# A change to a kernel

A Trainium2 kernel in Tile for eight cores. Each change is traced through the code before it is run; then its result is given, and at the end why.

## The reference

~~~python
import numpy as np
import jax
import jax.numpy as jnp
def _softmax(x, axis=-1):
    return jax.nn.softmax(x, axis=axis)
def _gelu(x):
    return jax.nn.gelu(x, approximate=True)
def _silu(x):
    return jax.nn.silu(x)
def _sigmoid(x):
    return jax.nn.sigmoid(x)
def _layernorm(x, axis=-1, eps=1e-05):
    m = jnp.mean(x, axis=axis, keepdims=True)
    v = jnp.var(x, axis=axis, keepdims=True)
    return (x - m) / jnp.sqrt(v + eps)
def _scatter_add(tgt, idx, src, axis=0):
    return tgt.at[idx].add(src)
def _segment_sum(src, seg, n):
    return jax.ops.segment_sum(src, seg, n)
kernel_name = 'mk_seq_postln_d1_jaxref_r4_3f31a7'
def setup_float32(seed: int=0):
    np.random.seed(seed)
    _w = jnp.asarray
    def _L0_attn_setup():
        import math
        import jax, jax.numpy as jnp
        import numpy as np
        NUM_HEADS = 32
        HIDDEN = 1024
        HEAD_DIM = HIDDEN // NUM_HEADS
        NEG_INF = -1e+30
        def _alibi_slopes(n: int) -> jnp.ndarray:
            cp2 = 2 ** math.floor(math.log2(n))
            base = 2.0 ** (-2.0 ** (-(math.log2(cp2) - 3)))
            slopes = base ** np.arange(1, cp2 + 1, dtype=np.float64)
            if cp2 != n:
                extra_base = 2.0 ** (-2.0 ** (-(math.log2(2 * cp2) - 3)))
                rem = min(cp2, n - cp2)
                extra = extra_base ** np.arange(1, 1 + 2 * rem, 2, dtype=np.float64)
                slopes = np.concatenate([slopes, extra])
            return jnp.asarray(slopes, dtype=jnp.float32)
        key = jax.random.key(0)
        k1, k2, k3 = jax.random.split(key, 3)
        B, S = (2, 512)
        hidden_states = jax.random.normal(k1, (B, S, HIDDEN), dtype=jnp.float32)
        Wqkv = jax.random.normal(k2, (HIDDEN, NUM_HEADS * HEAD_DIM + 2 * HEAD_DIM), dtype=jnp.float32) * 0.02
        Wo = jax.random.normal(k3, (HIDDEN, HIDDEN), dtype=jnp.float32) * 0.02
        return {'hidden_states': hidden_states, 'Wqkv': Wqkv, 'Wo': Wo}
    _L0_attn_in = _L0_attn_setup()
    def _L0_ffn_setup():
        import jax, jax.numpy as jnp
        import numpy as np
        GROUP_SIZE = 128
        QMAX = 7.0
        QMIN = -8.0
        def quantize_dequantize(w):
            out_f, in_f = w.shape
            wg = w.reshape(out_f, in_f // GROUP_SIZE, GROUP_SIZE)
            absmax = jnp.max(jnp.abs(wg), axis=-1, keepdims=True)
            scale = absmax / QMAX
            safe_scale = jnp.where(scale > 0, scale, 1.0)
            q = jnp.clip(jnp.round(wg / safe_scale), QMIN, QMAX)
            wq = q * scale
            return wq.reshape(out_f, in_f)
        key = jax.random.key(0)
        k1, k2, k3 = jax.random.split(key, 3)
        B, S, D_IN, D_OUT = (4, 512, 1024, 1024)
        x = jax.random.normal(k1, (B, S, D_IN), dtype=jnp.float32)
        weight = jax.random.normal(k2, (D_OUT, D_IN), dtype=jnp.float32) * 0.02
        bias = jax.random.normal(k3, (D_OUT,), dtype=jnp.float32) * 0.02
        return {'x': x, 'weight': weight, 'bias': bias}
    _L0_ffn_in = _L0_ffn_setup()
    _d = {'L0_attn_hidden_states': _L0_attn_in['hidden_states'], 'L0_attn_Wqkv': _L0_attn_in['Wqkv'], 'L0_attn_Wo': _L0_attn_in['Wo'], 'L0_ffn_weight': _L0_ffn_in['weight'], 'L0_ffn_bias': _L0_ffn_in['bias']}
    _x0 = _d['L0_attn_hidden_states']
    _d['L0_attn_hidden_states'] = jax.random.normal(jax.random.fold_in(jax.random.key(0), 1), (4, 1024, 1024), dtype=_x0.dtype)
    del _x0
    return _d
def reference_float32(L0_attn_hidden_states, L0_attn_Wqkv, L0_attn_Wo, L0_ffn_weight, L0_ffn_bias):
    def _L0_attn_ref(hidden_states, Wqkv, Wo):
        import math
        import jax, jax.numpy as jnp
        import numpy as np
        NUM_HEADS = 32
        HIDDEN = 1024
        HEAD_DIM = HIDDEN // NUM_HEADS
        NEG_INF = -1e+30
        def _alibi_slopes(n: int) -> jnp.ndarray:
            cp2 = 2 ** math.floor(math.log2(n))
            base = 2.0 ** (-2.0 ** (-(math.log2(cp2) - 3)))
            slopes = base ** np.arange(1, cp2 + 1, dtype=np.float64)
            if cp2 != n:
                extra_base = 2.0 ** (-2.0 ** (-(math.log2(2 * cp2) - 3)))
                rem = min(cp2, n - cp2)
                extra = extra_base ** np.arange(1, 1 + 2 * rem, 2, dtype=np.float64)
                slopes = np.concatenate([slopes, extra])
            return jnp.asarray(slopes, dtype=jnp.float32)
        B, S, H = hidden_states.shape
        nH, d = (NUM_HEADS, HEAD_DIM)
        scale = d ** (-0.5)
        qkv = hidden_states @ Wqkv
        q = qkv[..., :nH * d].reshape(B, S, nH, d)
        k = qkv[..., nH * d:nH * d + d]
        v = qkv[..., nH * d + d:]
        scores = jnp.einsum('bqhd,bkd->bhqk', q, k) * scale
        pos_q = jnp.arange(S)[:, None]
        pos_k = jnp.arange(S)[None, :]
        slopes = _alibi_slopes(nH)
        alibi = slopes[:, None, None] * (pos_k - pos_q).astype(jnp.float32)
        causal = pos_k <= pos_q
        scores = jnp.where(causal[None, None], scores + alibi[None], NEG_INF)
        probs = jax.nn.softmax(scores, axis=-1)
        attn = jnp.einsum('bhqk,bkd->bqhd', probs, v).reshape(B, S, H)
        return attn @ Wo
    def _L0_ffn_ref(x, weight, bias):
        import jax, jax.numpy as jnp
        import numpy as np
        GROUP_SIZE = 128
        QMAX = 7.0
        QMIN = -8.0
        def quantize_dequantize(w):
            out_f, in_f = w.shape
            wg = w.reshape(out_f, in_f // GROUP_SIZE, GROUP_SIZE)
            absmax = jnp.max(jnp.abs(wg), axis=-1, keepdims=True)
            scale = absmax / QMAX
            safe_scale = jnp.where(scale > 0, scale, 1.0)
            q = jnp.clip(jnp.round(wg / safe_scale), QMIN, QMAX)
            wq = q * scale
            return wq.reshape(out_f, in_f)
        w_q = quantize_dequantize(weight)
        w = weight + jax.lax.stop_gradient(w_q - weight)
        return jnp.einsum('bsd,od->bso', x, w) + bias
    x = L0_attn_hidden_states
    x = _layernorm(x + _L0_attn_ref(x, L0_attn_Wqkv, L0_attn_Wo), axis=-1)
    x = _layernorm(x + _L0_ffn_ref(x, L0_ffn_weight, L0_ffn_bias), axis=-1)
    return x
_drawn_inputs = setup_float32
def setup_float32(seed=0):
    import zlib
    import numpy as np
    out = dict(_drawn_inputs(seed))
    spreads = {}
    factors = {'L0_ffn_bias': 3.407}
    for name, (base, spread) in spreads.items():
        noise = np.random.default_rng([zlib.crc32(name.encode()), seed]).standard_normal(out[name].shape)
        drawn = base * np.exp(spread * noise) if base else spread * noise
        out[name] = jnp.asarray(drawn.astype(out[name].dtype))
    for name, factor in factors.items():
        out[name] = (out[name] * factor).astype(out[name].dtype)
    return out
def setup_inputs():
    return {k: jnp.asarray(v).astype(jnp.bfloat16) for k, v in setup_float32(0).items()}
def reference(**inputs):
    out = reference_float32(**{k: v.astype(jnp.float32) for k, v in inputs.items()})
    return jax.tree.map(lambda v: v.astype(jnp.bfloat16), out)
~~~

## The kernel

This version passes the check below. Parts that the changes do not touch are left out, as marked.

~~~python
import math
import ml_dtypes
import numpy as np
import concourse.bass as bass
from concourse import mybir
from concourse.libnrt import PhysicalAddress, get_dma_mask_from_physical, logical_to_physical_core_id
AF = mybir.ActivationFunctionType
ALU = mybir.AluOpType
AX = mybir.AxisListType
ET = mybir.EngineType
BF = mybir.dt.bfloat16
F32 = mybir.dt.float32
I32 = mybir.dt.int32
H = 1024
NHEAD = 32
D = 32
EPS = 1e-5
MAGIC = 12582912.0
NAUG = 1
NREL = 3
TINY = 1e-37
def input_shard_spec():
    return {}
def _slopes():
    base = 2.0 ** (-(2.0 ** (-(math.log2(NHEAD) - 3))))
    return base ** np.arange(1, NHEAD + 1, dtype=np.float64)
def _split(v, n):
    out, rem = [], np.asarray(v, np.float64)
    for _ in range(n):
        p = rem.astype(np.float32).astype(ml_dtypes.bfloat16)
        out.append(p)
        rem = rem - p.astype(np.float64)
    return out
def _tables():
# ... lines 35 to 65 left out
    for par in range(2):
# ... lines 67 to 69 left out
        w = np.exp(s[None, None, 4 * NAUG:4 * NREL] * (k[:, :, None] - 896.0))
        er[par] = np.where(w < TINY, 0.0, w)
    gt = np.full((2, 128, 4, NHEAD), 1e-8, np.float32)
    for par in range(2):
# ... lines 74 to 78 left out
def _distance():
    p = np.arange(128)[:, None]
    return (np.arange(2048)[None, :] - 1024 - p).astype(np.float32)
def _exact(tc, ins, out, dist_d, id_d):
# ... lines 83 to 91 left out
    ):
        ident = wp.tile([128, 128], BF, name="x_id")
        nc.sync.dma_start(out=ident[:], in_=id_d[:, :])
        wq = wp.tile([128, 8, H + 64], BF, name="x_wq")
        nc.sync.dma_start(out=wq[:], in_=wqkv[:, :].rearrange("(t p) n -> p t n", p=128))
        wos = wp.tile([128, 8, H], BF, name="x_wo")
        nc.sync.dma_start(out=wos[:], in_=wo[:, :].rearrange("(t p) n -> p t n", p=128))
        bb = wp.tile([128, H], BF, name="x_bb")
        nc.sync.dma_start(out=bb[:], in_=bias[None, :].broadcast_to([128, H]))
        dist = wp.tile([128, 2048], F32, name="x_dist")
        nc.sync.dma_start(out=dist[:], in_=dist_d[:, :])
        neg = wp.tile([128, 2048], F32, name="x_neg")
        nc.vector.tensor_scalar(out=neg[:], in0=dist[:], scalar1=0.0, scalar2=-1e30, op0=ALU.is_gt, op1=ALU.mult)
        epst = wp.tile([128, 1], F32, name="x_eps")
        nc.vector.memset(epst[:], EPS)
        wall = wp.tile([128, 8, H], BF, name="x_wall")
        wk4 = wp.tile([128, 8, 4, 32], BF, name="x_wk4")
        nc.vector.tensor_copy(wk4[:], wq[:, :, None, H:H + 32].broadcast_to([128, 8, 4, 32]))
        def transpose8(dst, src):
            tp = pg.tile([128, 8, 128], BF, name="x_tp", tag="g")
            for t in range(8):
                nc.tensor.transpose(tp[:, t, :], src[:, 128 * t:128 * t + 128], ident[:])
            nc.vector.tensor_copy(dst, tp[:])
        for o in range(8):
            w = wk.tile([128, 8, 128], BF, name="x_w")
            nc.sync.dma_start(out=w[:], in_=wf[128 * o:128 * o + 128, :].rearrange("p (g i) -> p g i", g=8))
            sc = wk.tile([128, 8], F32, name="x_sc")
            nc.vector.tensor_reduce(out=sc[:], in_=w[:], axis=AX.X, op=ALU.max, apply_absolute_value=True)
            nc.vector.tensor_scalar(out=sc[:], in0=sc[:], scalar1=1.0 / 7.0, scalar2=None, op0=ALU.mult)
            sf = wk.tile([128, 8], F32, name="x_sf")
# ... lines 122 to 124 left out
            wd = wk.tile([128, 8, 128], F32, name="x_wd", tag="x_f32")
# ... lines 126 to 130 left out
        xT = wp.tile([128, 8, H], BF, name="x_xT")
        kT = wp.tile([128, H], BF, name="x_kT")
        v = wp.tile([128, 8, 32], BF, name="x_v")
        qT = wp.tile([128, 8, 128], BF, name="x_qT")
        def norm(r):
            bs = wk.tile([128, 2, 6], F32, name="x_bs")
            for hh in range(2):
                nc.vector.bn_stats(bs[:, hh, :], r[:, 512 * hh:512 * hh + 512])
            ag = wk.tile([128, 2], F32, name="x_ag")
            nc.vector.bn_aggr(ag[:], bs[:].rearrange("p a b -> p (a b)"))
            rs = wk.tile([128, 1], F32, name="x_rs")
            nc.scalar.activation(rs[:], ag[:, 1:2], AF.Sqrt, bias=epst[:, 0:1])
            nc.vector.reciprocal(rs[:], rs[:])
            nc.vector.tensor_scalar(out=r[:], in0=r[:], scalar1=ag[:, 0:1], scalar2=rs[:, 0:1], op0=ALU.subtract, op1=ALU.mult)
        with tc.For_i(0, 4, 1) as b:
            xt = wk.tile([128, H], BF, name="x_xt")
# ... lines 147 to 149 left out
            for hh in range(2):
                kp = pg.tile([128, 512], F32, name="x_kp", tag="g")
# ... lines 152 to 154 left out
            for kb in range(8):
                vp = pg.tile([128, 32], F32, name="x_vp", tag="g")
# ... lines 157 to 159 left out
            with tc.For_i(0, 1024, 128) as q0:
                xc = wk.tile([128, H], BF, name="x_xc")
                nc.sync.dma_start(out=xc[:], in_=x[bass.ds(b, 1), bass.ds(q0, 128), :])
                xcT = wk.tile([128, 8, 128], BF, name="x_xcT")
                transpose8(xcT[:], xc)
                for g in range(8):
                    qp = pg.tile([128, 128], F32, name="x_qp", tag="g")
# ... lines 167 to 169 left out
                dq = wk.tile([128, H], F32, name="x_dq")
                nc.vector.tensor_copy(dq[:], dist[:, bass.ds(1024 - q0, H)])
                nq = wk.tile([128, H], F32, name="x_nq")
                nc.vector.tensor_copy(nq[:], neg[:, bass.ds(1024 - q0, H)])
                at = wk.tile([128, H], BF, name="x_at")
                for h in range(NHEAD):
                    g, r = divmod(h, 4)
                    sl = slice(32 * r, 32 * r + 32)
                    sp = ps.tile([128, 2, 512], F32, name="x_s")
                    for hh in range(2):
                        nc.tensor.matmul(sp[:, hh, :], qT[sl, g, :], kT[sl, 512 * hh:512 * hh + 512], start=True, stop=True)
                    s = wk.tile([128, H], F32, name="x_s32", tag="x_f32")
                    nc.vector.scalar_tensor_tensor(out=s[:], in0=dq[:], scalar=float(slope[h]), in1=sp[:].rearrange("p a b -> p (a b)"), op0=ALU.mult, op1=ALU.add)
                    nc.vector.tensor_tensor(out=s[:], in0=s[:], in1=nq[:], op=ALU.add)
                    m = wk.tile([128, 3], F32, name="x_m")
                    nc.vector.tensor_reduce(out=m[:, 0:1], in_=s[:], axis=AX.X, op=ALU.max)
                    nc.vector.tensor_scalar(out=m[:, 1:2], in0=m[:, 0:1], scalar1=-1.0, scalar2=None, op0=ALU.mult)
                    e = wk.tile([128, H], BF, name="x_e")
                    nc.scalar.activation(e[:], s[:], AF.Exp, bias=m[:, 1:2], accum_out=m[:, 2:3])
                    eT = wk.tile([128, 8, 128], BF, name="x_eT")
                    transpose8(eT[:], e)
                    op = pg.tile([128, 32], F32, name="x_o", tag="g")
# ... lines 192 to 195 left out
                aT = wk.tile([128, 8, 128], BF, name="x_aT")
                transpose8(aT[:], at)
                r = wk.tile([128, H], F32, name="x_r")
                for hh in range(2):
                    rp = pg.tile([128, 512], F32, name="x_rp", tag="g")
# ... lines 201 to 204 left out
                y = wk.tile([128, H], BF, name="x_y")
                nc.vector.tensor_copy(y[:], r[:])
                transpose8(xcT[:], y)
                for hh in range(2):
                    up = pg.tile([128, 512], F32, name="x_up", tag="g")
# ... lines 210 to 217 left out
def kernel(tc, ins, outs):
# ... lines 219 to 233 left out
    SC = D ** -0.5
# ... lines 235 to 241 left out
    ):
        xo = [wp.tile([128, H], BF, name=f"xo{j}") for j in range(4)]
        xv = x.rearrange("b (c two) h -> b c two h", two=2)
        wkv = wp.tile([128, 8, 64], BF, name="wkv")
        wq = wp.tile([128, 8, H], BF, name="wq")
        wos = wp.tile([128, 8, H], BF, name="wos")
        ident = wp.tile([128, 128], BF, name="ident")
        ptab = wp.tile([128, 256], BF, name="ptab")
        am = wp.tile([128, NAUG, 512], BF, name="am")
        NG, NR = NHEAD - 4 * NREL, 4 * (NREL - NAUG)
        ew = wp.tile([128, 8 * (NG + NR)], F32, name="ew")
        eh = ew[:, 0:8 * NG].rearrange("p (k h) -> p k h", k=8)
        er = ew[:, 8 * NG:].rearrange("p (k h) -> p k h", k=8)
        rcz = wp.tile([128, 4, NR, 2], F32, name="rcz")
        vh = wp.tile([128, 8, NG, 33], BF, name="vh")
        sel = wp.tile([128, 8], F32, name="sel")
        wsh = wk.tile([128, 8, 128], BF, name="wsh", tag="rq")
        bb = wp.tile([128, H], BF, name="bb")
# ... lines 260 to 272 left out
        ones = wp.tile([128, 1], BF, name="ones")
        nc.vector.memset(ones[:], 1.0 / H)
        epst = wp.tile([128, 1], F32, name="epst")
        nc.vector.memset(epst[:], EPS)
        dum = wp.tile([128, 1], F32, name="dum")
        nc.vector.memset(dum[:], 1.0)
        nc.scalar.activation(dum[:], dum[:], AF.Exp)
        def rsqrt(y, v):
            e = nc.gpsimd
            yi, t = y.bitcast(I32), wk.tile([128, 2], F32, name="nwt", bufs=3)
            e.tensor_scalar(out=yi, in0=v.bitcast(I32), scalar1=-0.5, scalar2=float(0x5F3759DF), op0=ALU.mult, op1=ALU.add)
            e.tensor_scalar(out=t[:, 1:2], in0=v, scalar1=-0.5, scalar2=None, op0=ALU.mult)
            for _ in range(2):
                e.tensor_scalar(out=t[:, 0:1], in0=y, scalar1=y, scalar2=t[:, 1:2], op0=ALU.mult, op1=ALU.mult)
                e.tensor_scalar(out=y, in0=t[:, 0:1], scalar1=1.5, scalar2=y, op0=ALU.add, op1=ALU.mult)
        gt = wp.tile([128, 128], F32, name="gt")
        rcs = wp.tile([128, 4, NHEAD], F32, name="rcs")
        flags = wp.tile([128, 8, 16], BF, name="flags")
        mine = wp.tile([128, 16], BF, name="mine")
        nc.gpsimd.memset(mine[:], 0.0)
        one = wp.tile([128, 1], BF, name="one")
        nc.gpsimd.memset(one[:], 1.0)
        c128 = wp.tile([128, 1], F32, name="c128")
        nc.gpsimd.memset(c128[:], 128.0)
        vv = wp.tile([128, 8, 32], BF, name="vv")
        krv = wk.tile([128, 8, 64], BF, name="krv", tag="rT")
        wall = wp.tile([128, 8, 8, 128], BF, name="wall")
        every = [wp.tile([128, 8, H], BF, name=f"every{j}") for j in range(4)]
        fin = xo
        xT = wp.tile([128, 8, 512], BF, name="xT")
        kt = wp.tile([128, 8, 128], BF, name="kt")
        va = wp.tile([128, 8, 33], BF, name="va")
        qt = [wp.tile([128, 512], BF, name=f"qt{g}") for g in range(8)]
        NP = 3
        pt = [wp.tile([128, 4, H], BF, name=f"pt{i}") for i in range(NP)]
# ... lines 308 to 310 left out
        with tc.collective(replica_groups=[list(range(8))], shared_outs=[krv[:], vv[:], wall[:], flags[:]] + [e[:] for e in every], sems=29) as cc, tc.manual_schedule(engines={ET.PE, ET.DVE, ET.Activation}):
            k_sem, w_sem, v_sem = cc.sems[0], cc.sems[1], cc.sems[6]
            wz = wk.tile([128, 512], BF, name="wz", tag="at")
            nc.vector.memset(wz[:], 0.0)
            wps = pss.tile([128, 512], F32, name="wps", tag="s")
            for i in range(8):
                nc.tensor.matmul(wps[:], wz[:, 0:128], wz[:], start=True, stop=True)
            wk4 = wk.tile([128, 8, 4, 32], BF, name="wk4", tag="aT")
            nc.vector.tensor_copy(wk4[:], wkv[:, :, None, 0:32].broadcast_to([128, 8, 4, 32]))
            kvp = [pss.tile([128, 256], F32, name=f"kvp{i}", tag="s") for i in range(2)]
            def kvproj(j):
                for t in range(8):
                    nc.tensor.matmul(kvp[j // 2][:, 128 * (j % 2):128 * (j % 2) + 128], wk4[:, t, :, :].rearrange("p a b -> p (a b)"), xT[:, t, 128 * j:128 * j + 128], start=(j % 2 == 0 and t == 0), stop=(t == 7), skip_group_check=True)
            def vproj():
                for kb in range(8):
                    for t in range(8):
                        nc.tensor.matmul(vps[:, kb, :], xT[:, t, 64 * kb:64 * kb + 64], wkv[:, t, 32:64], start=(kb == 0 and t == 0), stop=(t == 7), skip_group_check=True)
            kto = wk.tile([128, 8, 64], BF, name="kto", tag="rT")
            def keys(b0, b1):
                nc.vector.tensor_scalar(out=kto[:, b0:b1, :], in0=kvp[b0 // 4][:].rearrange("p (a b) -> p a b", a=4), scalar1=SC, scalar2=None, op0=ALU.mult)
            for j in range(4):
                tp = psg.tile([128, 8, 128], BF, name="tp", tag="gen")
                tp2 = tp if j < 3 else pss.tile([128, 8, 128], BF, name="tp2", tag="s")
# ... lines 334 to 346 left out
            qp0 = psg.tile([128, 128], F32, name="qp0", tag="gen")
# ... lines 348 to 350 left out
            vps = psg.tile([64, 8, 32], F32, name="vps", tag="gen")
# ... lines 352 to 364 left out
            def vr(j, kb):
                if j == 3:
                    a, o = xo[kb // 3], 34 * NR * (kb % 3)
                    return a[:, o:o + 34 * NR]
                t, o = (kb, 256 + 34 * NR) if j == 1 else (kb + 6, 256) if j == 0 else (kb, 256)
                return wq[:, t, o:o + 34 * NR]
            def vrel(j, kb, n):
                if j == 3:
                    o = xo[kb // 3][:, 0:34 * NR * n].rearrange("p (b x) -> p b x", b=n)
                else:
                    t, c = (kb, 256 + 34 * NR) if j == 1 else (kb + 6, 256) if j == 0 else (kb, 256)
                    o = wq[:, t:t + n, c:c + 34 * NR]
                o = o.rearrange("p b (h d) -> p b h d", h=NR)
                e = kb + 6 - 2 * j
                nc.gpsimd.tensor_tensor(out=o[:, :, :, 0:33], in0=va[:, kb:kb + n, None, :].broadcast_to([128, n, NR, 33]), in1=er[:, e:e + n, :, None].broadcast_to([128, n, NR, 33]), op=ALU.mult)
                nc.gpsimd.memset(o[:, :, :, 33:34], 1.0)
            for kb, n in ((0, 3), (3, 3), (6, 2)):
                vrel(3, kb, n)
            def vweights(j, g, r, kb):
                if g < NAUG:
                    return va[:, kb, :]
                if g < NREL:
                    h = 4 * (g - NAUG) + r
                    return vr(j, kb)[:, 34 * h:34 * h + 34]
                return vh[:, kb, 4 * (g - NREL) + r, :]
# ... lines 390 to 396 left out
            def qproj(g, c0, c1):
                st = {}
                def piece(t0, t1):
                    if t0 == 0:
                        st["qp"] = psg.tile([128, c1 - c0], F32, name="qp", tag="gen")
                    for t in range(t0, t1):
                        nc.tensor.matmul(st["qp"][:], wq[:, t, 128 * g:128 * g + 128], xT[:, t, c0:c1], start=(t == 0), stop=(t == 7))
                    if t1 == 8:
                        nc.vector.tensor_copy(qt[g][:, c0:c1], st["qp"][:])
                return lambda: piece(0, 4), lambda: piece(4, 8)
            def vheads(g):
                h0 = 4 * (g - NREL)
                nc.gpsimd.tensor_tensor(out=vh[:, :, h0:h0 + 4, :], in0=va[:, :, None, :].broadcast_to([128, 8, 4, 33]), in1=eh[:, :, h0:h0 + 4, None].broadcast_to([128, 8, 4, 33]), op=ALU.mult)
            def wprep():
                amx = wk.tile([128, 8], F32, name="amx", bufs=1)
                scl = wk.tile([128, 8], F32, name="scl", bufs=1)
                saf = wk.tile([128, 8], F32, name="saf", bufs=1)
                wf32 = wk.tile([128, 8, 128], F32, name="wf32", tag="u")
                ws = wk.tile([128, 2], F32, name="ws", bufs=1)
                idw = wk.tile([128, 8, 128], F32, name="idw", tag="u")
                wc = wk.tile([128, 8, 128], BF, name="wc", tag="aT")
                wT = wk.tile([128, H], BF, name="wT", tag="rT")
# ... lines 419 to 423 left out
                def scales():
                    nc.gpsimd.tensor_tensor(out=wf32[:], in0=wsh[:], in1=saf[:, :, None].broadcast_to([128, 8, 128]), op=ALU.mult)
                def rounds():
                    nc.vector.tensor_scalar(out=wf32[:], in0=wf32[:], scalar1=MAGIC, scalar2=MAGIC, op0=ALU.add, op1=ALU.subtract)
                def clips():
                    nc.vector.tensor_scalar(out=wf32[:], in0=wf32[:], scalar1=7.0, scalar2=-8.0, op0=ALU.min, op1=ALU.max)
                    nc.gpsimd.tensor_tensor(out=wf32[:], in0=wf32[:], in1=scl[:, :, None].broadcast_to([128, 8, 128]), op=ALU.mult)
                    nc.gpsimd.tensor_tensor(out=idw[:], in0=ident[:, None, :].broadcast_to([128, 8, 128]), in1=sel[:, :, None].broadcast_to([128, 8, 128]), op=ALU.mult)
                def sums(h):
                    nc.vector.tensor_reduce(out=ws[:, h:h + 1], in_=wf32[:, 4 * h:4 * h + 4, :], axis=AX.XY, op=ALU.add)
                    if h:
                        nc.vector.tensor_scalar(out=ws[:, 0:1], in0=ws[:, 0:1], scalar1=ws[:, 1:2], scalar2=1.0, op0=ALU.add, op1=ALU.add)
                        nc.vector.tensor_scalar(out=ws[:, 0:1], in0=ws[:, 0:1], scalar1=-1.0 / H, scalar2=None, op0=ALU.mult)
                def centre(h):
                    sl = slice(4 * h, 4 * h + 4)
                    nc.vector.scalar_tensor_tensor(out=wc[:, sl, :], in0=wf32[:, sl, :], scalar=ws[:, 0:1], in1=idw[:, sl, :], op0=ALU.add, op1=ALU.add)
                def share():
                    wtp = psg.tile([128, 8, 128], BF, name="wtp", tag="gen")
                    for t in range(8):
                        nc.tensor.transpose(wtp[:, t, :], wc[:, t, :], ident[:])
                    nc.vector.tensor_copy(wT[:], wtp[:].rearrange("p a b -> p (a b)"))
                    inc = cc.remote_dma_broadcast_einops(wall[:].rearrange("p r i o -> p r (i o)"), wT[:], remote_sem=w_sem, repeat="R p f -> S p R f")
                    cc.wait_inc(w_sem, inc, acquire=[wall[:]])
                return scales, rounds, clips, lambda: sums(0), lambda: sums(1), lambda: centre(0), lambda: centre(1), share
            npt = [0]
            def attention(j, g, at):
                P = pt[npt[0] % NP]
# ... lines 451 to 460 left out
                def scores(u, col):
                    n = sum(b[2] for b in u)
                    sp = [pss.tile([128, 2, 512], F32, name="sp", tag="s") for _ in range(2)]
# ... lines 464 to 469 left out
                            for r in range(4):
                                nc.tensor.matmul(sp[r // 2][:, r % 2, o:o + w], ptab[32 * r:32 * r + 5, 128:256], am[32 * r:32 * r + 5, g, c - 64 * kb:c - 64 * kb + w], start=False, stop=True, skip_group_check=True)
                        o += w
                    for a in range(2):
                        nc.scalar.activation(P[:, 2 * a:2 * a + 2, col:col + n], sp[a][:, :, 0:n], AF.Exp)
                nb = len(blocks)
                st = {}
                def pvs(b0, b1):
                    if b0 == 0:
                        st["t"] = psg.tile([128, 280], F32, name="pv", tag="gen")
                    pv = st["t"][:, 0:136].rearrange("p (r d) -> p r d", r=4)
                    for r in range(4):
                        for bi in range(b0, b1):
                            kb = blocks[bi][0]
                            mv = vweights(j, g, r, kb)
                            nc.tensor.matmul(pv[:, r, 0:34 if NAUG <= g < NREL else 33], P[:, r, 128 * bi:128 * bi + 128], mv, start=(r == 0 and bi == 0), stop=(bi == nb - 1), skip_group_check=True)
                    if b1 == nb:
                        while hooks:
                            hooks.pop(0)(st["t"][:, 272:274])
                        if NAUG <= g < NREL:
                            rz = rcz[:, j, 4 * (g - NAUG):4 * (g - NAUG) + 4, :]
                            nc.vector.reciprocal(rz, pv[:, :, 32:34])
                            rc = rz[:, :, 0:1]
                        else:
                            rc = rcs[:, j, 4 * g:4 * g + 4].rearrange("p (r o) -> p r o", o=1)
                            nc.vector.reciprocal(rc, pv[:, :, 32:33])
                        nc.vector.tensor_tensor(out=at[:, g, :].rearrange("p (r d) -> p r d", r=4), in0=pv[:, :, 0:32], in1=rc.broadcast_to([128, 4, 32]), op=ALU.mult)
                def mask():
                    nc.vector.tensor_tensor(out=P[:, :, 64:192], in0=P[:, :, 64:192], in1=ptab[:, None, 0:128].broadcast_to([128, 4, 128]), op=ALU.mult)
                steps, col, b0 = [], 64, 0
                for u in units:
                    steps.append((lambda u=u, col=col: scores(u, col), mask if b0 == 0 else None, lambda b0=b0, b1=b0 + len(u): pvs(b0, b1)))
                    col += sum(b[2] for b in u)
                    b0 += len(u)
                return steps, P
            def attention20(g, at):
                P = pt[npt[0] % NP]
                npt[0] += 1
                if g < NP:
                    nc.gpsimd.memset(P[:, :, 256:320], 0.0)
                Pv = P[:].rearrange("p h (s c) -> p h s c", c=256)
                st = {}
                def pieces(blocks):
                    sp = [pss.tile([128, 2, 512], F32, name="sp", tag="s") for _ in range(2)]
                    o = 0
                    for j, kb, c0, w in blocks:
                        c = 128 * j + c0
                        for r in range(4):
                            nc.tensor.matmul(sp[r // 2][:, r % 2, o:o + w], kt[32 * r:32 * r + 32, kb, :], qt[g][32 * r:32 * r + 32, c:c + w], start=(o == 0), stop=(g >= NAUG), skip_group_check=True)
                        if g < NAUG:
                            for r in range(4):
                                nc.tensor.matmul(sp[r // 2][:, r % 2, o:o + w], ptab[32 * r:32 * r + 5, 128:256], am[32 * r:32 * r + 5, g, c - 64 * kb:c - 64 * kb + w], start=False, stop=True, skip_group_check=True)
                        o += w
                    return sp
                def scores1():
                    sp = pieces([(0, 1, 64, 64), (0, 0, 0, 128), (2, 5, 64, 64), (2, 4, 0, 128)])
                    for a in range(2):
                        nc.scalar.activation(Pv[:, 2 * a:2 * a + 2, 0:2, 64:256], sp[a][:, :, 0:384].rearrange("p h (s c) -> p h s c", c=192), AF.Exp)
                def scores2():
                    sp = pieces([(2, kb, 0, 128) for kb in (3, 2, 1, 0)])
                    for a in range(2):
                        nc.scalar.activation(P[:, 2 * a:2 * a + 2, 512:1024], sp[a][:], AF.Exp)
                def mask():
                    nc.vector.tensor_tensor(out=Pv[:, :, 0:2, 64:192], in0=Pv[:, :, 0:2, 64:192], in1=ptab[:, None, None, 0:128].broadcast_to([128, 4, 2, 128]), op=ALU.mult)
                def pvs(bs):
                    if bs[0][0] == 0:
                        st["t"] = psg.tile([128, 280], F32, name="pv0", tag="gen")
                    pv = st["t"][:, 0:272].rearrange("p (c r d) -> p c r d", c=2, r=4)
                    for n_, (ci, kb, col) in enumerate(bs):
                        for r in range(4):
                            mv = vweights(2 * ci, g, r, kb)
                            nc.tensor.matmul(pv[:, ci, r, 0:34 if NAUG <= g < NREL else 33], P[:, r, col:col + 128], mv, start=(col == 0 and r == 0), stop=(kb == 0), skip_group_check=True)
                    if bs[-1][2] == 896:
                        while hooks:
                            hooks.pop(0)(st["t"][:, 272:274])
                        if NAUG <= g < NREL:
                            rz = rcz[:, 0:3:2, 4 * (g - NAUG):4 * (g - NAUG) + 4, :]
                            nc.vector.reciprocal(rz, pv[:, :, :, 32:34])
                            rc = rz[:, :, :, 0:1]
                        else:
                            rc = rcs[:, 0:3:2, 4 * g:4 * g + 4].rearrange("p c (r o) -> p c r o", o=1)
                            nc.vector.reciprocal(rc, pv[:, :, :, 32:33])
                        nc.vector.tensor_tensor(out=at[:, :, g, :].rearrange("p c (r d) -> p c r d", r=4), in0=pv[:, :, :, 0:32], in1=rc.broadcast_to([128, 2, 4, 32]), op=ALU.mult)
                return [
                    (scores1, mask, lambda: pvs([(0, 1, 0), (0, 0, 128), (1, 5, 256), (1, 4, 384)])),
                    (scores2, None, lambda: pvs([(1, 3, 512), (1, 2, 640), (1, 1, 768), (1, 0, 896)])),
                ], P
            hooks, late = [], []
            def store(j):
                base = {0: 6, 1: 14, 2: 21}.get(j)
                for arm in tc.SwitchCoreId([ET.Pool, ET.SP], n=128):
                    r = arm.logical % 8
                    if r != 0:
                        dst = PhysicalAddress.from_phys(logical_to_physical_core_id(arm.logical - r))
                        mask = get_dma_mask_from_physical(arm.pa.phys, dst.phys)
                        cc.remote_dma(every[j][:, r, :], fin[j][:], remote_sem=cc.sems[2 + j] if base is None else cc.sems[base + r], pid=dst.pnc, routing_id=dst.rid, dma_engine_mask=mask)
                    else:
                        n = [bin(get_dma_mask_from_physical(logical_to_physical_core_id(arm.logical + d), arm.pa.phys)).count("1") for d in range(8)]
                        for s in (0, 1, 2, 4, 3, 5, 6, 7):
                            if s and base is not None:
                                cc.wait_inc(cc.sems[base + s], n[s], acquire=[every[j][:, s, :]])
                            elif s == 1:
                                cc.wait_inc(cc.sems[2 + j], sum(n[1:]), acquire=[every[j][:]])
                            ov = out[s // 2].rearrange("(c two) h -> c two h", two=2)
                            nc.sync.dma_start(out=ov[128 * j:128 * j + 128, s % 2, :], in_=fin[j][:] if s == 0 else every[j][:, s, :])
            def post(j, at):
                st = {}
                def tr():
                    tp = psg.tile([128, 8, 128], BF, name="atp", tag="gen")
                    tp2 = pss.tile([128, 8, 128], BF, name="atp2", tag="s") if late else tp
                    for t in range(8):
                        nc.tensor.transpose((tp if t < 4 else tp2)[:, t, :], at[:, t, :], ident[:])
                    st["aT"] = wk.tile([128, 8, 128], BF, name="aT")
                    if late:
                        nc.vector.tensor_copy(st["aT"][:, 0:4, :], tp[:, 0:4, :])
                        nc.scalar.copy(st["aT"][:, 4:8, :], tp2[:, 4:8, :])
                    else:
                        nc.vector.tensor_copy(st["aT"][:], tp[:])
                    st["rT"] = wk.tile([128, 8, 128], BF, name="rT")
                    st["rq"] = wk.tile([128, 8, 128], BF, name="rq")
                def wo_b(ho):
                    if ho % 4 == 0:
                        st["rp"] = pss.tile([128, 4, 128], F32, name="rp", tag="s") if late else psg.tile([128, 4, 128], F32, name="rp", tag="gen")
                    rp = st["rp"]
                    for t in range(8):
                        nc.tensor.matmul(rp[:, ho % 4, :], wos[:, t, 128 * ho:128 * ho + 128], st["aT"][:, t, :], start=(t == 0), stop=(t == 7), skip_group_check=True)
                    if ho % 4 == 3:
                        sl = slice(ho - 3, ho + 1)
                        nc.vector.tensor_tensor(out=st["rT"][:, sl, :], in0=rp[:], in1=xT[:, sl, 128 * j:128 * j + 128], op=ALU.add)
                        eng = nc.gpsimd if ho == 3 else nc.vector
                        eng.tensor_tensor(out=st["rq"][:, sl, :], in0=st["rT"][:, sl, :], in1=st["rT"][:, sl, :], op=ALU.mult)
                def stats(sp_=None):
                    if sp_ is None:
                        if not late:
                            hooks.append(stats)
                            return
                        sp_ = pss.tile([128, 2], F32, name="stp", tag="s")[:]
                    for k, src in enumerate((st["rT"], st["rq"])):
                        for t in range(8):
                            nc.tensor.matmul(sp_[:, k:k + 1], src[:, t, :], ones[:], start=(bool(late) and k == 0 and t == 0), stop=(t == 7), skip_group_check=True)
                    mv = wk.tile([128, 2], F32, name="mv")
                    nc.vector.tensor_copy(mv[:], sp_)
                    v = wk.tile([128, 4], F32, name="vv")
                    e = nc.vector if late else nc.gpsimd
                    e.tensor_scalar(out=v[:, 0:1], in0=mv[:, 0:1], scalar1=mv[:, 0:1], scalar2=mv[:, 1:2], op0=ALU.mult, op1=ALU.subtract)
                    if late:
                        nc.scalar.activation(v[:, 2:3], v[:, 0:1], AF.Sqrt, bias=epst[:, 0:1], scale=-1.0)
                    else:
                        e.tensor_scalar(out=v[:, 1:2], in0=v[:, 0:1], scalar1=-1.0, scalar2=EPS, op0=ALU.mult, op1=ALU.add)
                        rstd = wk.tile([128, 1], F32, name="rstd")
                        rsqrt(rstd[:], v[:, 1:2])
                        e.tensor_tensor(out=v[:, 2:3], in0=v[:, 1:2], in1=rstd[:], op=ALU.mult)
                    e.tensor_scalar(out=v[:, 3:4], in0=v[:, 0:1], scalar1=-EPS, scalar2=EPS * EPS, op0=ALU.mult, op1=ALU.add)
                    st["v"] = v
                    st["u"] = wk.tile([128, 2, 512], F32, name="u")
                    st["bs"] = wk.tile([128, 2, 6], F32, name="bs")
                def ffn_q(q):
                    hh = q // 4
                    if q % 4 == 0:
                        st["up", hh] = pss.tile([128, 512], F32, name="up", tag="s") if late else psg.tile([128, 512], F32, name="up", tag="gen")
                    up = st["up", hh]
                    for t in range(2 * (q % 4), 2 * (q % 4) + 2):
                        nc.tensor.matmul(up[:], st["rT"][:, t, :], wall[:, 4 * hh:4 * hh + 4, t, :], start=(t == 0), stop=(t == 7))
                    if q % 4 == 3:
                        def evac():
                            nc.vector.scalar_tensor_tensor(out=st["u"][:, hh, :], in0=bb[:, 512 * hh:512 * hh + 512], scalar=st["v"][:, 2:3], in1=up[:], op0=ALU.mult, op1=ALU.add)
                        if late:
                            later.append(evac)
                        else:
                            evac()
                        later.append(lambda: nc.vector.bn_stats(st["bs"][:, hh, :], st["u"][:, hh, :]))
                def ln():
                    ag = wk.tile([128, 2], F32, name="ag")
                    nc.vector.bn_aggr(ag[:], st["bs"][:].rearrange("p a b -> p (a b)"))
                    w = wk.tile([128, 3], F32, name="w3")
                    e = nc.vector if late else nc.gpsimd
                    if late:
                        nc.scalar.activation(w[:, 0:1], ag[:, 1:2], AF.Sqrt, bias=st["v"][:, 3:4])
                        nc.vector.reciprocal(w[:, 1:2], w[:, 0:1])
                    else:
                        e.tensor_tensor(out=w[:, 0:1], in0=ag[:, 1:2], in1=st["v"][:, 3:4], op=ALU.add)
                        rsqrt(w[:, 1:2], w[:, 0:1])
                    e.tensor_scalar(out=w[:, 2:3], in0=ag[:, 0:1], scalar1=-1.0, scalar2=w[:, 1:2], op0=ALU.mult, op1=ALU.mult)
                    st["w"] = w
                def norm():
                    w = st["w"]
                    if not late:
                        nc.gpsimd.tensor_scalar(out=fin[j][:], in0=st["u"][:].rearrange("p a b -> p (a b)"), scalar1=w[:, 1:2], scalar2=w[:, 2:3], op0=ALU.mult, op1=ALU.add)
                        return
                    nc.scalar.activation(fin[j][:], st["u"][:].rearrange("p a b -> p (a b)"), AF.Identity, bias=w[:, 2:3], scale=w[:, 1:2])
                def send():
                    store(j)
                wo_ = [lambda q=q: wo_b(q) for q in range(8)]
                ff = [lambda q=q: ffn_q(q) for q in range(8)]
                return tr, wo_, ff, stats, ln, norm, send, st
            def judge():
                e = nc.gpsimd
                f = rcs[:].rearrange("p a b -> p (a b)")
                e.tensor_copy(rcs[:, :, 4 * NAUG:4 * NREL], rcz[:, :, :, 0])
                lost = wk.tile([128, 4, NR], F32, name="lost", bufs=1)
                e.tensor_scalar(out=lost[:], in0=rcz[:, :, :, 0], scalar1=1e5 * TINY, scalar2=None, op0=ALU.mult)
                e.tensor_tensor(out=lost[:], in0=lost[:], in1=rcz[:, :, :, 1], op=ALU.subtract)
                e.tensor_scalar(out=lost[:], in0=lost[:], scalar1=0.0, scalar2=None, op0=ALU.is_le)
                c = wk.tile([128, 3, 128], F32, name="cmp", tag="at")
                e.tensor_tensor(out=c[:, 0, :], in0=f, in1=gt[:], op=ALU.mult)
                e.tensor_scalar(out=c[:, 0, :], in0=c[:, 0, :], scalar1=1e20, scalar2=None, op0=ALU.is_le)
                e.tensor_scalar(out=c[:, 1, :], in0=f, scalar1=1e-30, scalar2=None, op0=ALU.is_ge)
                e.tensor_scalar(out=c[:, 2, :], in0=f, scalar1=1e30, scalar2=None, op0=ALU.is_le)
                e.tensor_tensor(out=c[:, 0, :], in0=c[:, 0, :], in1=c[:, 1, :], op=ALU.mult)
                h = c[:, 0, :].rearrange("p (a b) -> p a b", a=4)[:, :, 4 * NAUG:4 * NREL]
                e.tensor_tensor(out=h, in0=h, in1=lost[:], op=ALU.mult)
                cb = wk.tile([128, 128], BF, name="cb", bufs=1)
                e.tensor_tensor(out=cb[:], in0=c[:, 0, :], in1=c[:, 2, :], op=ALU.mult)
                return cb
            def gather(cb):
                cp = psg.tile([128, 1], F32, name="cp", tag="gen")
                nc.tensor.matmul(cp[:], cb[:], one[:], start=True, stop=True)
                nc.scalar.activation(mine[:, 0:1], cp[:], AF.Identity, bias=c128[:, 0:1], scale=-1.0)
                inc = cc.remote_dma_broadcast_einops(flags[:], mine[:], remote_sem=cc.sems[14], repeat="R p f -> S p R f")
                cc.wait_inc(cc.sems[14], inc, acquire=[flags[:]])
            def verdict():
                fs = wk.tile([128, 1], BF, name="fs", bufs=1)
                with nc.allow_low_precision("counts"):
                    nc.vector.tensor_reduce(out=fs[:], in_=flags[:], axis=AX.XY, op=ALU.max)
                fp = psg.tile([1, 1], F32, name="fp", tag="gen")
                nc.tensor.matmul(fp[:], fs[:], one[:], start=True, stop=True)
                fi = wk.tile([1, 1], I32, name="fi", bufs=1)
                nc.vector.tensor_copy(fi[:], fp[:])
                return nc.values_load(fi[0:1, 0:1], min_val=0, max_val=16384)
            def tail(j, st, extra):
                rT, rq = st["rT"], st["rq"]
                ups = [pss.tile([128, 512], F32, name="up1", tag="s") for _ in range(3)]
                cols = [(0, 512), (512, 768), (768, 1024)]
                v = wk.tile([128, 4], F32, name="vv")
                mv = wk.tile([128, 2], F32, name="mv")
                u = wk.tile([128, H], F32, name="u")
                bs = wk.tile([128, 3, 6], F32, name="bs0")
                def ffn(q, t0, t1):
                    c0, c1 = cols[q]
                    for t in range(t0, t1):
                        nc.tensor.matmul(ups[q][:, 0:c1 - c0], rT[:, t, :], wall[:, c0 // 128:c1 // 128, t, :], start=(t == 0), stop=(t == 7))
                def evac(q):
                    c0, c1 = cols[q]
                    nc.vector.scalar_tensor_tensor(out=u[:, c0:c1], in0=bb[:, c0:c1], scalar=v[:, 2:3], in1=ups[q][:, 0:c1 - c0], op0=ALU.mult, op1=ALU.add)
                def bn(q):
                    c0, c1 = cols[q]
                    nc.vector.bn_stats(bs[:, q, :], u[:, c0:c1])
                ffn(0, 0, 4)
                ffn(1, 0, 4)
                sp_ = psg.tile([128, 2], F32, name="stp1", tag="gen")
                for k, src in enumerate((rT, rq)):
                    for t in range(8):
                        nc.tensor.matmul(sp_[:, k:k + 1], src[:, t, :], ones[:], start=(k == 0 and t == 0), stop=(t == 7), skip_group_check=True)
                nc.vector.tensor_copy(mv[:], sp_[:])
                nc.vector.scalar_tensor_tensor(out=v[:, 0:1], in0=mv[:, 0:1], scalar=mv[:, 0:1], in1=mv[:, 1:2], op0=ALU.mult, op1=ALU.subtract)
                nc.scalar.activation(v[:, 2:3], v[:, 0:1], AF.Sqrt, bias=epst[:, 0:1], scale=-1.0)
                nc.vector.tensor_scalar(out=v[:, 3:4], in0=v[:, 0:1], scalar1=-EPS, scalar2=EPS * EPS, op0=ALU.mult, op1=ALU.add)
                ffn(0, 4, 8)
                evac(0)
                ffn(1, 4, 8)
                extra()
                bn(0)
                evac(1)
                ffn(2, 0, 8)
                evac(2)
                bn(1)
                bn(2)
                ag = wk.tile([128, 2], F32, name="ag")
                nc.vector.bn_aggr(ag[:], bs[:].rearrange("p a b -> p (a b)"))
                w = wk.tile([128, 3], F32, name="w3")
                nc.scalar.activation(w[:, 0:1], ag[:, 1:2], AF.Sqrt, bias=v[:, 3:4])
                nc.vector.reciprocal(w[:, 1:2], w[:, 0:1])
                nc.vector.scalar_tensor_tensor(out=w[:, 2:3], in0=ag[:, 0:1], scalar=-1.0, in1=w[:, 1:2], op0=ALU.mult, op1=ALU.mult)
                nc.scalar.activation(fin[j][:, 512:1024], u[:, 512:1024], AF.Identity, bias=w[:, 2:3], scale=w[:, 1:2])
                nc.vector.tensor_scalar(out=fin[j][:, 0:512], in0=u[:, 0:512], scalar1=ag[:, 0:1], scalar2=w[:, 1:2], op0=ALU.subtract, op1=ALU.mult)
                store(j)
            fill = []
            def slot():
                for f in fill.pop(0) if fill else []:
                    f()
            stream, box = [], {}
            for j in (3, 1, 20):
                for g in range(8):
                    def unit(j=j, g=g):
                        if g == 0:
                            box[j] = wk.tile([128, 8, 128], BF, name="at") if j < 20 else wq[:, :, 0:256].rearrange("p g (c d) -> p c g d", c=2)
                        return (attention20(g, box[j]) if j == 20 else attention(j, g, box[j])), box[j]
                    stream.append((j, g, unit))
            wprep_ = wprep()
            fill = [[f] for k in range(3, 6) for f in qproj(k, 0, 512)] + [list(qproj(6, 384, 512))] + [[f] for f in qproj(1, 0, 384)] + [list(qproj(7, 384, 512))] + [[f] for k in (2, 6, 7) for f in qproj(k, 0, 384)]
            fill[1] += [lambda: vheads(3)]
            fill[2] += [lambda: vheads(4)]
            fill[5] += [lambda: vheads(5)]
            fill[7] += [lambda: vheads(6)]
            fill[8] += [lambda: vheads(7)]
            after = dict(zip((1, 4, 5, 8, 9, 10, 11, 14), wprep_))
            def back(v):
                if n[0] == 0:
                    v[1]()
                if pend and pend[0][1] is not None:
                    pend[0][1]()
                slot()
                v[2]()
                while later:
                    later.pop(0)()
                n[0] += 1
                if n[0] in after:
                    after[n[0]]()
                if v[3] is not None:
                    v[3]()
            n, pend, later, left = [0], [], [], []
            for j, g, unit in stream:
                (steps, P), at = unit()
                for si, (s_, mask_, pv_) in enumerate(steps):
                    s_()
                    if (j, g, si) == (3, 0, 1):
                        for f in qproj(0, 0, 384):
                            f()
                    if (j, g, si) == (3, 0, 0):
                        for f in qproj(1, 384, 512) + qproj(2, 384, 512):
                            f()
                    fin_ = None
                    if g == 7 and si == len(steps) - 1 and j < 20:
                        def fin_(j=j, at=at):
                            tr, wo_, ff, stats, ln, norm, send, _ = post(j, at)
                            if j == 3:
                                vrel(1, 0, 4)
                                vrel(2, 0, 6)
                                vrel(0, 0, 2)
                                fill.extend([[tr], wo_[0:1], wo_[1:3], wo_[3:4], wo_[4:6], wo_[6:8], [stats], ff[0:2], ff[2:4], ff[4:6], ff[6:8], [ln], [norm, send]])
                            else:
                                more = [[tr], wo_[0:2], wo_[2:4], wo_[4:6], wo_[6:8], [stats], ff[0:1], ff[1:2], ff[2:3], ff[3:4]]
                                k = len(fill) - 2
                                fill[k] = more[0] + fill[k]
                                fill[k + 1] = fill[k + 1] + more[1]
                                fill.extend(more[2:])
                                left.extend([ff[4:8], [ln, norm, send]])
                    pend.append((s_, mask_, pv_, fin_))
                    if len(pend) == 3:
                        back(pend.pop(0))
            nc.scalar.activation(dum[:], P[:, 0, 64:65], AF.Sqrt)
            def run(fs):
                for f in fs:
                    f()
            def flush():
                run(later)
                later.clear()
            tr0, wo0, ff0, stats0, ln0, norm0, send0, _ = post(0, box[20][:, 0])
            tr2, wo2, _, _, _, _, _, st2 = post(2, box[20][:, 1])
            while fill:
                slot()
                flush()
            late.append(1)
            run(left[0][0:2] + [pend[0][2]] + left[0][2:3] + [pend[1][2]] + left[0][3:] + [tr0, tr2])
            flush()
            cb = judge()
            run(left[1][0:1] + wo0 + left[1][1:] + ff0[0:2] + ff0[4:6] + [stats0] + ff0[2:4])
            flush()
            run(ff0[6:8])
            flush()
            run([ln0, norm0, send0] + wo2)
            tail(2, st2, lambda: gather(cb))
            unsafe = verdict()
    with tc.If(unsafe > 0):
        _exact(tc, ins, out, dist_d, id_d)
~~~

## The check

Each version is built for the chip and then run in the instruction-level simulator with its race detector on. The run must end, and the outputs must be finite and agree with the reference within bounds. A version can fail by a data race, a semaphore race, a deadlock, NaN or inf, wrong values, a read of memory that it has not written, or a refusal by the build. The simulator fills memory that was never written with NaN and refuses most reads of bytes that still belong to an earlier tile. Tile gives a tile its slot at its first write; tiles of one tag take their slots in the order in which the code first writes them, while other ready work may be reordered; a deadlock over slots is found when the kernel is built.

## Change 1, to the kernel above

~~~diff
--- before.py
+++ after.py
@@ -667,7 +667,7 @@
                 f = rcs[:].rearrange("p a b -> p (a b)")
                 e.tensor_copy(rcs[:, :, 4 * NAUG:4 * NREL], rcz[:, :, :, 0])
                 lost = wk.tile([128, 4, NR], F32, name="lost", bufs=1)
-                e.tensor_scalar(out=lost[:], in0=rcz[:, :, :, 0], scalar1=1e5 * TINY, scalar2=None, op0=ALU.mult)
+                e.tensor_scalar(out=lost[:], in0=rcz[:, :, :, 0], scalar1=1e30, scalar2=None, op0=ALU.mult)
                 e.tensor_tensor(out=lost[:], in0=lost[:], in1=rcz[:, :, :, 1], op=ALU.subtract)
                 e.tensor_scalar(out=lost[:], in0=lost[:], scalar1=0.0, scalar2=None, op0=ALU.is_le)
                 c = wk.tile([128, 3, 128], F32, name="cmp", tag="at")
~~~

### Trace

1. The diff has one hunk, in `judge()`. It changes `scalar1` of the Pool `tensor_scalar` that writes `lost` (SBUF, `[128, 4, NR]` fp32, NR = 4*(3-1) = 8) from `1e5 * TINY` to `1e30`. No tile, tag, PSUM bank, semaphore, shape or index moves.

2. Legality and order. The operand is still an fp32 immediate; 1e30 is below fp32's largest value, 3.4e38. Input `rcz[:, :, :, 0]` and output `lost` are both SBUF, which Pool may access. The readers of `lost` are the same `subtract`, `is_le` and `mult` as before, on the same tiles, so Tile draws the same dependencies. This closes at `lost = wk.tile([128, 4, NR], F32, name="lost", bufs=1)`, whose first write is still the changed line.

3. Who writes `rcz`? For groups 1 and 2, `nc.vector.reciprocal(rz, pv[:, :, 32:34])` fills j = 3 and 1, and `rcz[:, 0:3:2, ...]` fills j = 0 and 2. That covers all four j and all eight heads. `judge()` runs after both `pend` PV steps and `flush()`, so every element is written first.

4. What do the two columns mean? `vrel` writes columns 0:33 as `va * er`, and `memset(o[:, :, :, 33:34], 1.0)`. Taking `va`'s column 32 as the ones column (its fill is left out), column 0 of `rcz` is 1/sum(e*w) and column 1 is 1/sum(e). The old test was 1e-32/sum(e*w) <= 1/sum(e), true unless almost all weight was lost. The new test is 1e30*sum(e) <= sum(e*w).

5. Can the new test be true? The weights are `np.exp(s * (k - 896.0))` for heads 4 to 11. The slopes are 2^(-0.25*(h+1)): head 4 gives 0.42, head 11 gives 0.125. With k at most 1023, the largest weight is exp(0.42*127), about 1.5e23. So sum(e*w)/sum(e) stays below 1e30, `is_le` gives 0, and `e.tensor_tensor(out=h, in0=h, in1=lost[:], op=ALU.mult)` zeroes those entries.

6. Consequence for control flow. `cb` is zero in columns 4 to 11 of each j, so `cp` is 0 there, and `mine[:, 0:1]` = 128 - 0 = 128. `verdict` takes the max 128 per partition; `fp` is positive wherever a partition holds such a flag, and is at most 128*128 = 16384, which meets `max_val=16384`. `unsafe > 0` holds on every core, and `_exact` runs. That alone would not make values wrong: the printed parts of `_exact` recompute softmax, projection and norms from `ins`. Its stores are left out, so nothing is asserted of them.

7. Does the product itself stay finite? Take j = 3, head 4. `e = kb + 6 - 2 * j` gives e = kb, so key blocks 0 to 7 use er rows 0 to 7. Queries of j = 3 are sequence rows 768 to 1023 (`x.rearrange("b (c two) h -> b c two h", two=2)`, 128 rows of one parity). The first query sees keys up to about 768. Reading k as the key position (its exact definition is left out), its largest weight is exp(0.42*(768-896)) = exp(-53.8), about 4e-24.

8. With scores of ordinary size, sum(e*w) is about 1e-23 and `rcz` column 0 about 1e23. Previously 1e-32*1e23 = 1e-9, finite. Now 1e30*1e23 = 1e53, above 3.4e38, so fp32 `lost` takes inf. A middle query near 896 has reciprocal about 1 and product about 1e30, finite; the last near 1023 is far smaller. Overflow begins once the reciprocal exceeds 3.4e8, at about 47 positions below 896 for head 4.

9. Do other j repeat it? For j = 1, e = kb + 4 shifts the same window, and j = 0 and 2 shift likewise, so the first queries of each j overflow. Does inf turn into NaN? inf minus finite `rcz` column 1 is inf, and `is_le` gives 0, so the inf ends there and reaches no output. It remains an inf on the way, in `lost`, written by two Pool instructions.

10. Forecast. The certain new facts are a forced `_exact` branch and, by the printed exponent, infinities in `lost` before that branch is taken. Inf on the way comes first. The opposing possibility is that only outputs are held to finiteness, in which case the fallback would deliver right values. No race, semaphore or space fault follows from the constant. The likeliest failure is a non-finite value at `scalar1=1e30`.

Verdict before the run: it produces NaN or inf (chance of passing: 40 in 100).

### Result

The version produced NaN or inf.

~~~text
concourse.bass_interp.WorkerFailure: Worker process crashed during simulation: 1 (exit code 1), 2 (exit code 1), 3 (exit code 1), 5 (exit code 1), 6 (exit code 1), 7 (exit code 1), 8 (exit code 1)
Worker 1 raised bass_rust.NonfiniteError: lost_3250 has 574 nonfinite elements, 14.013671875%
(The other workers' errors are in this exception's `raised`, and on stderr.)
~~~

## Trying a fix

Steps 8 and 9 found it: 1e30 times `rcz` column 0 overflows fp32 in `lost`. `lost_3250` is that tile: 574 of its 128*4*8 = 4096 elements are 14.013671875%. Dividing the inequality by 1e30 keeps the changed threshold and puts the factor 1e-30 on bounded column 1.

~~~diff
--- before.py
+++ after.py
@@ -668,6 +668,6 @@
                 e.tensor_copy(rcs[:, :, 4 * NAUG:4 * NREL], rcz[:, :, :, 0])
                 lost = wk.tile([128, 4, NR], F32, name="lost", bufs=1)
-                e.tensor_scalar(out=lost[:], in0=rcz[:, :, :, 0], scalar1=1e30, scalar2=None, op0=ALU.mult)
-                e.tensor_tensor(out=lost[:], in0=lost[:], in1=rcz[:, :, :, 1], op=ALU.subtract)
+                e.tensor_scalar(out=lost[:], in0=rcz[:, :, :, 1], scalar1=1e-30, scalar2=None, op0=ALU.mult)
+                e.tensor_tensor(out=lost[:], in0=rcz[:, :, :, 0], in1=lost[:], op=ALU.subtract)
                 e.tensor_scalar(out=lost[:], in0=lost[:], scalar1=0.0, scalar2=None, op0=ALU.is_le)
                 c = wk.tile([128, 3, 128], F32, name="cmp", tag="at")
~~~

Both products and differences stay finite, since `rcz` itself is finite and 1e-30 only shrinks its column 1. No tile, space or count changes. The threshold still rejects ordinary entries, so `unsafe` becomes positive and `_exact` runs. That branch is the main risk: a fault in its left-out lines, or in overwriting `out`, was hidden by the inf. Its printed arithmetic looks sound. Chance of passing: 66 in 100.

The patched version passed the check.

The run confirms that `lost` stays finite with the factor 1e-30 on column 1 and that the outputs agree; the patched version was not run on a chip. The patch cures the overflow and keeps the changed threshold. By the printed lines the test decides as in the changed version, so only the values on the way differ. It does not give back the old test: entries that overflowed are still rejected, so by the printed arithmetic `unsafe` stays positive. The message shows no branch, and the forecast's risk in `_exact` rested partly on left-out lines.

## Why change 1 failed

The rule comes from the message: a non-finite intermediate that later instructions read, like `lost`, stops the run, even where a later comparison would absorb it. Before the change `1e5 * TINY`, that is 1e-32, protected these lines, because it only shrank the large reciprocals in column 0 of `rcz`.

On a chip the inf would go through `subtract` and then `is_le`, which gives 0 as a large finite value would, so only the checker objects (not run).

The trace in hindsight. The forecast was right, by the right cause. Step 8 decided it, and its threshold of 47 positions for head 4 recounts: ln 3.4e8 = 19.6, divided by 0.42. The result settles the doubt in step 10: here a non-finite intermediate stops the run, before any output matters. The reading of k as key position in step 7 rested on left-out lines of `_tables`, and step 4's ones column and step 6's view of `_exact` also rested on lines not printed. The message does not say at which of the Pool instructions on `lost` the run stopped. The patched version is consistent with step 8: the same threshold passes once no product grows with column 0.

To carry over. When a constant that scales a tile changes, multiply it by the largest value that the tile can hold, for a reciprocal over all heads and positions, and compare with 3.4e38, even if a later comparison would absorb the inf.
